# A change to a kernel

A Trainium2 kernel in raw Bass. Each change is traced through the code before it is run; then its result is given, and at the end why.

## The inputs

The reference program's inputs, by name, type and shape:

~~~text
x: float32 [8, 256, 128]
ctx_1024: float32 [8, 64, 128]
mask_SxS2_if1: int32 [256, 64]
mask_BxS2_bk0: bool [8, 64]
L0_xattn_w_sim: float32 [384]
L0_xattn_b_sim: float32 [1]
L0_xattn_W_qv: float32 [512, 128]
L0_xattn_b_qv: float32 [128]
L0_ffn_gate_w: float32 [128, 8]
L0_ffn_gate_b: float32 [8]
L0_ffn_w1: float32 [8, 128, 512]
L0_ffn_b1: float32 [8, 512]
L0_ffn_w2: float32 [8, 512, 128]
L0_ffn_b2: float32 [8, 128]
L1_xattn_Wq: float32 [128, 128]
L1_xattn_bq: float32 [128]
L1_xattn_Wk: float32 [128, 128]
L1_xattn_bk: float32 [128]
L1_xattn_Wv: float32 [128, 128]
L1_xattn_bv: float32 [128]
L1_xattn_Wo: float32 [128, 128]
L1_xattn_bo: float32 [128]
L1_ffn_bn_gamma: float32 [128]
L1_ffn_bn_beta: float32 [128]
L1_ffn_w_q: float32 [2048, 128]
L1_ffn_keys_p: float32 [8, 32, 2, 128]
L1_ffn_down: float32 [8192, 128]
L1_ffn_up: float32 [8192, 128]
L2_xattn_q_w: float32 [128, 128]
L2_xattn_q_b: float32 [128]
L2_xattn_kv_w: float32 [128, 256]
L2_xattn_kv_b: float32 [256]
L2_xattn_proj_w: float32 [128, 128]
L2_xattn_proj_b: float32 [128]
L2_ffn_router_w0: float32 [128, 32]
L2_ffn_wg0: float32 [32, 128, 64]
L2_ffn_wu0: float32 [32, 128, 64]
L2_ffn_wd0: float32 [32, 64, 128]
L2_ffn_router_w1: float32 [128, 32]
L2_ffn_wg1: float32 [32, 128, 64]
L2_ffn_wu1: float32 [32, 128, 64]
L2_ffn_wd1: float32 [32, 64, 128]
L3_xattn_Wq: float32 [128, 1024]
L3_xattn_bq: float32 [1024]
L3_xattn_Wk: float32 [128, 1024]
L3_xattn_bk: float32 [1024]
L3_xattn_Wv: float32 [128, 1024]
L3_xattn_bv: float32 [1024]
L3_xattn_Wo: float32 [1024, 128]
L3_xattn_bo: float32 [128]
L3_xattn_ln_gamma: float32 [128]
L3_xattn_ln_beta: float32 [128]
L3_ffn_gate_w: float32 [64, 128]
L3_ffn_gate_bias: float32 [64]
L3_ffn_We_gate: float32 [64, 128, 64]
L3_ffn_We_up: float32 [64, 128, 64]
L3_ffn_We_down: float32 [64, 64, 128]
L3_ffn_Ws_gate: float32 [128, 64]
L3_ffn_Ws_up: float32 [128, 64]
L3_ffn_Ws_down: float32 [64, 128]
~~~

## The kernel

This version passes the check below. Parts that the changes do not touch are left out, as marked.

~~~python
from contextlib import ExitStack
import concourse.bass as bass
from concourse import mybir
F32 = mybir.dt.float32
F32R = mybir.dt.float32r
BF16 = mybir.dt.bfloat16
I32 = mybir.dt.int32
U32 = mybir.dt.uint32
U8 = mybir.dt.uint8
ALU = mybir.AluOpType
ACT = mybir.ActivationFunctionType
AX = mybir.AxisListType
# ... lines 13 to 26 left out
E2, E3, FH = 32, 64, 64
# ... lines 28 to 31 left out
class Tally:
    def __init__(self, eng, sem):
        self.eng, self.sem, self.n = eng, sem, 0
# ... lines 35 to 70 left out
class Core:
    def __init__(self, nc, ctx, dram):
        self.nc, self.ctx, self.dram = nc, ctx, dram
        self.own_sems, self.last_sems = [], []
        self.offset = {}
        def sb(name, shape, dt=F32):
            self.offset[name] = nc.sbuf_base
            return ctx.enter_context(nc.sbuf_tensor(name, shape, dt))
        self.X = sb("X", [P, NT, D])
        self.XN = sb("XN", [P, NT, D])
        self.XT = sb("XT", [P, T])
        self.RA = sb("RA", [P, 12288])
        self.RB = sb("RB", [P, 16384])
        self.RC = sb("RC", [P, 8448])
        self.RW = sb("RW", [P, 4096])
        self.identf = sb("identf", [P, P])
        self.identb = sb("identb", [P, P], BF16)
        self.RD = sb("RD", [P, 3584])
        self.head16 = sb("head16", [P, H])
        self.head8 = sb("head8", [P, H // 2])
        self.vmask = sb("vmask", [P, 2, 32])
        self.iota = sb("iota", [P, E2])
        self.before = sb("before", [P, G3 * G3])
        self.gates = sb("gates", [P, 2 * E2 + E3])
        self.eps = sb("eps", [P, 1])
        self.root = sb("root", [P, TPB])
        self.aggr = sb("aggr", [P, NT, 2])
        self.cols = sb("cols", [P, NCOLS])
        self.rows = sb("rows", [P, NROWS])
        self.ctxT = sb("ctxT", [P, B * C])
        self.stats = sb("stats", [P, NT, 6])
        self.mom = sb("mom", [P, 8, NT])
        self.region = {"RA": self.RA, "RB": self.RB, "RC": self.RC, "RD": self.RD}
        self.PS = ctx.enter_context(nc.psum_tensor("PS", [P, 8, BLK], F32))
        self.PB = self.PS[:].bitcast(BF16)
    def rounded(self, name, region, at, width, partitions=P):
        return self.nc.alloc_sbuf_tensor_at(name, [partitions, width], F32R, offset=self.offset[region] + 4 * at)[:]
    def sem(self, name):
        self.own_sems.append(self.nc.alloc_semaphore(name=name))
        return self.own_sems[-1]
    def lasting_sem(self, name):
        return self.ctx.enter_context(self.nc.semaphore(name))
# ... lines 113 to 122 left out
def over(ap, axis, n):
    ap = ap.unsqueeze(axis)
    shape = list(ap.shape)
    shape[axis] = n
    return ap.broadcast_to(shape)
class Norm:
    def __init__(self, k, name, src, turn=True, counted=False):
        self.k, self.src, self.turn = k, src, turn
        self.counted = counted
        self.var_ready = k.sem(f"{name}_var_ready")
        self.std_ready = k.sem(f"{name}_std_ready")
        self.xn_ready = k.sem(f"{name}_xn_ready")
        self.xt_turned = k.sem(f"{name}_xt_turned")
        self.xt_ready = k.sem(f"{name}_xt_ready")
def count_tile(dve, k, src, t, added, n, paced):
    dve.wait_ge(added, n)
    if paced is not None and not isinstance(n, int):
        dve.sem_inc(paced, 1)
    return dve.bn_stats(k.stats[:, t, :], src[:, t, :])
def norm_vector(dve, k, nm, own, loaded=None, between=None):
    st, mom = k.stats, k.mom
    mean2, dif, m2, difsq, var, mean, std, rstd = (mom[:, j, :] for j in range(8))
    if not nm.counted:
        for t in range(NT):
            if loaded and t % TPB == 0:
                dve.wait_ge(loaded[t // TPB], 16)
            own.mark(dve.bn_stats(st[:, t, :], nm.src[:, t, :]))
        own.wait()
    own.mark(dve.tensor_tensor(mean2, st[:, :, 1], st[:, :, 4], ALU.add))
    own.mark(dve.tensor_tensor(dif, st[:, :, 1], st[:, :, 4], ALU.subtract))
    own.settle(dve.tensor_tensor(m2, st[:, :, 2], st[:, :, 5], ALU.add))
# ... lines 154 to 163 left out
def norm_scalar(act, k, nm, first=None, high=None):
    act.wait_ge(nm.var_ready, 1)
    act.activation(k.mom[:, 6, :], k.mom[:, 4, :], ACT.Sqrt, bias=k.eps[:, 0:1],
# ... lines 167 to 175 left out
class SplitNorm(Norm):
    def __init__(self, k, name, src, region, at, counted=False):
        super().__init__(k, name, src, counted=counted)
        self.XH, self.XL = k.rounded(f"{name}_x_high", region, at, T), k.rounded(f"{name}_x_rest", "XN", 0, T)
        self.xh_ready, self.xl_ready = k.sem(f"{name}_xh_ready"), k.sem(f"{name}_xl_ready")
# ... lines 181 to 235 left out
def loads(sp, k):
# ... lines 237 to 240 left out
    sp.dma_start(k.gates[:, 0:2 * E2], dram["router2"]).then_inc(k.small_loaded, 16)
    sp.dma_start(k.gates[:, 2 * E2:], dram["gw3"]).then_inc(k.small_loaded, 16)
# ... lines 243 to 256 left out
    sp.dma_start(k.RC[:, 3584:4608], dram["up"]).then_inc(k.keys_loaded, 16)
# ... lines 258 to 284 left out
class Pieces:
    def __init__(self, k, name, region, at, pieces, rows=P):
        self.pieces = []
        for n, (width, rest_region, rest_at) in enumerate(pieces):
            self.pieces.append((k.region[region][0:rows, at:at + width],
                                k.rounded(f"{name}_high{n}", region, at, width, rows),
                                k.rounded(f"{name}_rest{n}", rest_region, rest_at, width, rows)))
            at += width
    def cut(self, at, width):
        for piece in self.pieces:
            if at < piece[0].shape[1]:
                return tuple(a[:, at:at + width] for a in piece)
            at -= piece[0].shape[1]
    def pair(self, at, width=P):
        return self.cut(at, width)[1:]
class Split:
    def __init__(self, k, name):
        self.rounded, self.subtracted = k.sem(f"{name}_rounded"), k.sem(f"{name}_subtracted")
        self.ready, self.paced = k.sem(f"{name}_parts_split"), k.sem(f"{name}_paced")
# ... lines 304 to 306 left out
    def subtract(self, pool, n, span):
        whole, high, rest = span
        pool.wait_ge(self.rounded, n + 1)
        pool.sem_inc(self.paced, 1)
        pool.tensor_tensor(rest, whole, rest, ALU.subtract).then_inc(self.subtracted, 1)
    def finish(self, act, n, span):
        whole, high, rest = span
        act.wait_ge(self.subtracted, n + 1)
        act.sem_inc(self.paced, 1)
# ... lines 316 to 319 left out
def similarity_attention(k):
    nc, PS, RB = k.nc, k.PS, k.RB
# ... lines 322 to 358 left out
    with nc.Block() as block:
# ... lines 360 to 450 left out
            for m, span in enumerate(early_spans):
                early.finish(act, m, span)
            for m, span in enumerate(later_spans):
                later.finish(act, m, span)
        @block.tensor
        def _(pe):
            keep_busy(pe, k, HC, 16)
            norm_tensor(pe, k, nm)
            pe.wait_ge(w_ready, 1)
            for t in range(NT):
                b = t // 2
                if t % TPB == 0:
                    pe.wait_ge(nm.xt_ready, t // TPB + 1)
                pe.matmul(sim_ps[:, t, :], k.XT[:, bass.ts(t, P)], R[:, bass.ts(b, C)], start=True, stop=False)
                mm = pe.matmul(sim_ps[:, t, :], w2b, k.ctxT[:, bass.ts(b, C)], start=False, stop=True)
            mm.then_inc(sim_ready, 1)
            keep_busy(pe, k, HC, 10)
            pe.wait_ge(max_ready, 1)
            for j in range(2):
                mm = pe.transpose(PS[0:B, MT, bass.ts(j, P)], q2[:, j, :], k.identf[:])
            mm.then_inc(mt_ready, 1)
            keep_busy(pe, k, HC, 22)
            pe.wait_ge(a_ready, 1)
            for t in range(NT):
                mm = pe.transpose(PS[0:C, t // TPB, bass.ts(t % TPB, P)], sim[:, t, :], k.identf[:])
                if t % TPB == TPB - 1:
                    mm.then_inc(at_turned, 1)
            pe.wait_ge(batt_ready, 1)
            for j in range(2):
                mm = pe.transpose(PS[:, BC, bass.ts(j, B)], batt[:, bass.ts(j, P)], k.identf[0:B, 0:B])
            mm.then_inc(bc_turned, 1)
            pe.wait_ge(k.l0x_loaded, 32)
            for b in range(B):
                pe.wait_ge(at_ready, b // 2 + 1)
                mm = pe.matmul(PS[:, b // 2, bass.ts(b % 2, S)], k.ctxK[:, b, :], AT[:, bass.ts(b, S)],
                               start=True, stop=True)
                if b % 2:
                    mm.then_inc(hq_done, 1)
            pe.wait_ge(bc_ready, 1)
            for b in range(B):
                for j in range(2):
                    mm = pe.matmul(PS[:, HC, b:b + 1], k.XN[:, 2 * b + j, :], bcol[:, j, b:b + 1],
                                   start=(j == 0), stop=(j == 1))
            mm.then_inc(hc_done, 1)
            for q in range(NB):
                if q == NB - 1:
                    pe.wait_ge(w14_ready, 1)
                pe.wait_ge(hq_ready, q + 1)
                tiles = range(TPB * q, TPB * (q + 1))
                o = [PS[:, 4 + q, bass.ts(t % TPB, P)] for t in tiles]
                for t in tiles:
                    pe.matmul(o[t % TPB], HQ[:, bass.ts(t, P)], k.Wqv[:, 1, :], start=(t % TPB == 0), stop=False,
                              skip_group_check=True)
                    pe.matmul(o[t % TPB], F3[:, bass.ts(t, P)], k.Wqv[:, 2, :], start=False, stop=False,
                              skip_group_check=True)
                pe.wait_ge(w14_ready, 2 * q + 2)
                for t in tiles:
                    mm = pe.matmul(o[t % TPB], k.XT[:, bass.ts(t, P)], w14[:, t // 2, :], start=False, stop=True,
# ... lines 509 to 518 stand in the diff
    pe.matmul(out, wh, xl, start=False, stop=False)
    return pe.matmul(out, wl, xh, start=False, stop=stop)
class Ahead(Split):
    def __init__(self, k, name, pieces, width, loaded, count):
        super().__init__(k, name)
        self.pieces, self.width, self.loaded, self.count = pieces, width, loaded, count
    def span(self, i, r):
        return tuple(a[:, bass.ts(i, self.width)] for a in self.pieces[r])
class Later(Split):
    def __init__(self, k, name, first, jobs, needs):
        super().__init__(k, name)
        self.first, self.jobs, self.needs = first, jobs, needs
    def need(self, pe, what, c):
        if (what, c) in self.needs:
            pe.wait_ge(self.ready, self.needs[what, c])
class Experts:
    GATE, UP, ACC, TURN = 0, 2, 6, 7
    def __init__(self, k, name, passes, func, nm, ring, later=None, parts=False, rest_at=None, by_block=False, lag=3, early=(), pick_at=0):
        self.k, self.passes, self.func, self.parts = k, passes, func, parts
        self.nm, self.XH, self.XL, self.later = nm, nm.XH, nm.XL, later
        self.by_block, self.early = by_block, early
        self.early_spread, self.picked = k.sem(f"{name}_early_spread"), k.sem(f"{name}_picked")
        self.pick = k.RB[:, pick_at:pick_at + P * len(early)]
        region, at = ring
        self.ring = [k.region[region][:, at + BLK * n:at + BLK * (n + 1)] for n in range(SLOTS)]
        self.gate_ready = k.sem(f"{name}_gate_ready")
        self.acted = k.sem(f"{name}_acted")
        self.up_ready = k.sem(f"{name}_up_ready")
        self.multiplied = k.sem(f"{name}_multiplied")
        self.spread_loaded = [k.sem(f"{name}_spread_loaded{n}") for n in range(SLOTS)]
        self.weighted = k.sem(f"{name}_weighted")
        self.rounded = k.sem(f"{name}_hid_rounded")
        self.hidden_ready = k.sem(f"{name}_hidden_ready")
        self.down_done = k.sem(f"{name}_down_done")
        self.acc_read = k.sem(f"{name}_acc_read")
        self.out_turned = k.sem(f"{name}_out_turned")
        self.out_added = k.sem(f"{name}_out_added")
        self.paced, self.paced_count = k.sem(f"{name}_paced"), k.sem(f"{name}_paced_count")
        self.K = len(passes[0])
        self.gates = 2 if passes[0][0].up is not None else 4
        self.M = [k.RW[:, bass.ts(1 + n, BLK)] for n in range(2)]
        self.OT = k.RW[:, bass.ts(3, BLK)]
        self.lag = lag
        self.even = self.K // 4 * 4
        self.HID, self.HIGH, self.REST = [], [], []
        high = k.rounded(f"{name}_hid_high", "RB", 0, 5 * BLK)
        rest_at = rest_at or [5 * BLK + n * BLK for n in range(5)]
        rest = [k.rounded(f"{name}_hid_rest{n}", "RB", at, BLK) for n, at in enumerate(rest_at)]
        for c in range(self.K):
            slot = c % 4 if c < self.even else 4
            self.HID.append(k.RW[:, bass.ts(4 + (slot + 2) % 4 if slot < 4 else 0, BLK)])
            self.HIGH.append(high[:, bass.ts(slot, BLK)])
            self.REST.append(rest[slot])
        self.no, self.last, n = [], {}, -1
        for c, st in enumerate(passes[0]):
            n += st.spread is not None and st.fresh
            self.no.append(n)
            if st.spread is not None:
                self.last[n] = c
        self.KS = n + 1
# ... lines 579 to 585 left out
    def gate_user(self, j, c):
        return self.bank_user(j, c) if self.gates == 2 else self.slot_user(j, c)
# ... lines 588 to 593 left out
    def spread_steps(self):
        return [(g, i, c, n) for g, steps in enumerate(self.passes) for i in range(NB)
                for c, n in enumerate(self.no) if steps[c].spread is not None and steps[c].fresh]
    def blocks(self, eng, block):
        if self.parts:
            for g, steps in enumerate(self.passes):
                for i in range(NB):
                    block(g * NB + i, i, g, steps, steps if i else self.passes[max(g - 1, 0)])
            return
        for g, steps in enumerate(self.passes):
            before = self.passes[max(g - 1, 0)]
            block(g * NB, 0, g, steps, before)
            with eng.Fori(1, NB) as i:
                block(i + g * NB, i, g, steps, steps)
def j_first(j):
    return isinstance(j, int) and j == 0
def spread_early(pe, e, r):
    rows = r.WT.shape[0]
    pe.wait_ge(r.wt_ready, 1)
    pe.wait_ge(e.picked, len(e.early))
    for n, bank in enumerate(e.early):
        first, count = e.passes[0][e.last[n]].spread
        pe.matmul(e.k.PS[:, bank, :], e.pick[0:rows, bass.ts(n, P)], r.WT[:, 0:BLK], start=True, stop=True).then_inc(e.early_spread, 1)
def make_pick(dve, e):
    for n in range(len(e.early)):
        first, count = e.passes[0][e.last[n]].spread
        dve.tensor_copy(e.pick[:, bass.ts(n, P)].rearrange("p (f e) -> p f e", e=count),
                        over(e.k.identf[:, first:first + count], 1, P // count)).then_inc(e.picked, 1)
def store_early(act, e):
    for n, bank in enumerate(e.early):
        act.wait_ge(e.early_spread, n + 1)
        act.activation(e.ring[n], e.k.PS[:, bank, :], ACT.Copy).then_inc(e.spread_loaded[n], 16)
def wait_user(eng, sem, count):
    if count is not None:
        eng.wait_ge(sem, count)
def experts_tensor(pe, e, r, extra=None, late=None):
    k, K, PS = e.k, e.K, e.k.PS
    def down(j, c, st):
        pe.wait_ge(e.hidden_ready, j * K + c + 1)
        rows = slice(0, st.rows)
        product3(pe, PS[:, e.ACC, :], st.down, (e.HIGH[c][rows, :], e.REST[c][rows, :]),
                 start=(c == 0 and extra is None), stop=(c == K - 1)).then_inc(e.down_done, 1)
    def turn():
        for r in range(TPB):
            mm = pe.transpose(PS[:, e.TURN, bass.ts(r, P)], e.OT[:, bass.ts(r, P)], k.identf[:])
        mm.then_inc(e.out_turned, 1)
    def block(j, i, g, steps, before):
        first = isinstance(j, int) and j == 0
        if e.by_block:
            pe.wait_ge(e.nm.xl_ready, j + 1)
        elif first:
            pe.wait_ge(e.nm.xl_ready, NB)
        if e.later and isinstance(i, int) and i == 0 and g > 0:
            e.later.need(pe, "pass", g)
        x = (e.XH[:, bass.ts(i, BLK)], e.XL[:, bass.ts(i, BLK)])
        for c, st in enumerate(steps):
            wait_user(pe, e.weighted, e.gate_user(j, c))
            if first and e.later:
# ... lines 652 to 659 stand in the diff
                product3(pe, PS[0:st.rows, e.UP + c % 2, :], st.up, x, True, True).then_inc(e.up_ready, 1)
            if first and c == 0 and e.parts and not e.by_block:
                r.turn(pe, 0)
            if first and c == 1 and not e.by_block:
                if not e.parts:
                    route_turn(pe, k, r)
                if e.early:
                    spread_early(pe, e, r)
            if e.parts and j + 1 < NB and c == r.TURNED:
                r.turn(pe, j + 1)
            if c >= e.lag:
                if c == e.lag and known(j, 1):
                    pe.wait_ge(e.acc_read, j)
                if c == e.lag and first and not e.parts:
                    pe.wait_ge(r.wt_ready, NB)
                if c == e.lag and extra is not None:
                    pe.sem_inc(e.paced, 1)
                    extra(pe, i)
                if first and e.later:
                    e.later.need(pe, "down", c - e.lag)
                down(j, c - e.lag, steps[c - e.lag])
            elif known(j, 1):
                down(j - 1, K - e.lag + c, before[K - e.lag + c])
            if c == e.lag + 1 and known(j, 1):
                turn()
            if late:
                late(j, c)
    e.blocks(pe, block)
    last = len(e.passes) * NB - 1
    for c in range(K - e.lag, K):
        down(last, c, e.passes[-1][c])
    pe.wait_ge(e.acc_read, last + 1)
    turn()
def experts_scalar(act, e, r, late=None):
    PS, K = e.k.PS, e.K
    def copy_sum(blocks):
        act.wait_ge(e.down_done, blocks * K)
        act.activation(e.OT, PS[:, e.ACC, :], ACT.Copy).then_inc(e.acc_read, 1)
    def round_hidden(j, c, st):
        act.wait_ge(e.weighted, j * K + c + 1)
        wait_user(act, e.down_done, e.slot_user(j, c))
        act.activation(e.HIGH[c][0:st.rows, :], e.HID[c][0:st.rows, :], ACT.Copy).then_inc(e.rounded, 1)
    def block(j, i, g, steps, before):
        for c, st in enumerate(steps):
            if c == e.lag and known(j, 1):
                copy_sum(j)
            act.wait_ge(e.gate_ready, j * K + c + 1)
            gate = PS[0:st.rows, e.GATE + c % e.gates, :]
            act.activation(gate, gate, e.func, bias=st.bias).then_inc(e.acted, 1)
            if isinstance(j, int) and j == 0 and c == 1 and not e.by_block:
                if not e.parts:
                    route_store(act, e.k, r)
                elif not e.early:
                    r.store(act, 0)
                if e.early:
                    store_early(act, e)
            if e.parts and j + 1 < NB and c == r.STORED:
                r.store(act, j + 1)
            if c >= 1:
                round_hidden(j, c - 1, steps[c - 1])
            elif known(j, 1):
                round_hidden(j - 1, K - 1, before[K - 1])
            job = e.job(j, i, g, c)
            if job:
                e.later.round(act, job[1])
            job = e.job(j, i, g, c - 2)
            if job:
                e.later.finish(act, *job)
            if late:
                late(j, c)
    e.blocks(act, block)
    round_hidden(len(e.passes) * NB - 1, K - 1, e.passes[-1][K - 1])
    copy_sum(len(e.passes) * NB)
def experts_vector(dve, e, count=True, late=None):
    k, PS, K = e.k, e.k.PS, e.K
    place = lambda slots, c, st: slots[c][0:st.rows, :]
    def add_sum(block, i):
        dve.wait_ge(e.out_turned, block)
        x = k.X[:, bass.ts(i, TPB), :].rearrange("p t d -> p (t d)")
        dve.tensor_tensor(x, x, PS[:, e.TURN, :], ALU.add).then_inc(e.out_added, 1)
    def count_block(blocks, i):
        if count:
            for r in range(TPB):
                count_tile(dve, k, k.X, i * TPB + r, e.out_added, blocks, e.paced_count)
    def block(j, i, g, steps, before):
        for c, st in enumerate(steps):
            m = j * K + c
            rows = slice(0, st.rows)
            factor, n = None, e.no[c]
# ... lines 749 to 758 stand in the diff
                    dve.tensor_tensor(product, factor, up, ALU.mult).then_inc(e.multiplied, 1)
                dve.wait_ge(e.multiplied, m + 1)
                factor = product
            dve.wait_ge(e.acted, m + 1)
            wait_user(dve, e.hidden_ready, e.slot_user(j, c))
            dve.tensor_tensor(place(e.HID, c, st), factor, PS[rows, e.GATE + c % e.gates, :],
                              ALU.mult).then_inc(e.weighted, 1)
            if late:
                late(j, c)
            if c == e.lag + 2 and known(j, 1):
                add_sum(j, i - 1 if known(i, 1) else NB - 1)
            if c == e.lag + 3 and g == len(e.passes) - 1 and known(i, 1):
                count_block(j, i - 1)
    e.blocks(dve, block)
    last = len(e.passes) * NB - 1
    add_sum(last + 1, NB - 1)
    count_block(last + 1, NB - 1)
def experts_sync(sp, e, r, between=None):
    k = e.k
    if e.parts:
        r.keep(sp, 0)
    else:
        for q in range(NB):
            sp.wait_ge(r.wt_ready, q + 1)
            sp.dma_start(r.kept[:, bass.ts(q, BLK)], r.WT[:, bass.ts(q, BLK)]).then_inc(r.kept_ready[q], 16)
    for at, (g, i, c, n) in enumerate(e.spread_steps()):
        if e.parts and g == 0 and i + 1 < NB and c == r.KEPT:
            r.keep(sp, i + 1)
        if g == 0 and n == 0:
            sp.wait_ge(r.kept_ready[i], 16)
        if at < len(e.early):
            continue
        if at >= SLOTS:
            j, m = divmod(at - SLOTS, e.KS)
            sp.wait_ge(e.weighted, j * e.K + e.last[m] + 1)
        first, count = e.passes[g][c].spread
        rows = over(r.kept[first:first + count, bass.ts(i, BLK)], 0, P // count)
        sp.dma_start(e.ring[n % SLOTS], rows).then_inc(e.spread_loaded[n % SLOTS], 16)
        if between and n == 9:
            between(g * NB + i)
def experts_gpsimd(pool, e, late=None):
    def block(j, i, g, steps, before):
        for c, st in enumerate(steps):
            pool.wait_ge(e.rounded, j * e.K + c + 1)
            wait_user(pool, e.down_done, e.slot_user(j, c))
            hid, high, rest = (slots[c][0:st.rows, :] for slots in (e.HID, e.HIGH, e.REST))
            pool.tensor_tensor(rest, hid, high, ALU.subtract).then_inc(e.hidden_ready, 1)
            job = e.job(j, i, g, c + 1)
            if job:
                e.later.subtract(pool, *job)
            if late:
                late(j, c)
    e.blocks(pool, block)
class Route:
    LOGITS, TURN = 4, 4
    def __init__(self, k, name, experts, groups):
        self.k, self.E, self.G, self.R = k, experts, groups, NT * groups
        n = NT * groups * experts
        RB = k.RB
        self.rows = lambda at: RB[:, at:at + n].rearrange("p (r e) -> p r e", e=experts)
        self.L, self.W, self.T1, self.T2 = (self.rows(at) for at in (0, 1024, 2048, 3072))
        self.top = RB[:, 5632:5632 + 8 * self.R].rearrange("p (r j) -> p r j", j=8)
        self.at = RB[:, 5888:5888 + 8 * self.R].bitcast(U32).rearrange("p (r j) -> p r j", j=8)
        self.z = RB[:, 6144:6144 + self.R]
        self.rz = RB[:, 6208:6208 + self.R]
        self.WT = RB[0:groups * experts, 6272:6272 + T]
        self.kept = k.nc.dram_tensor(f"{name}_kept", (groups * experts, T), F32, kind="Internal").ap()
        self.kept_ready = [k.sem(f"{name}_kept_ready{q}") for q in range(NB)]
        self.logits_ready = k.sem(f"{name}_logits_ready")
        self.shifted = k.sem(f"{name}_route_shifted")
        self.exped = k.sem(f"{name}_route_exped")
        self.w_ready = k.sem(f"{name}_w_ready")
        self.w_turned = k.sem(f"{name}_w_turned")
        self.wt_ready = k.sem(f"{name}_wt_ready")
        self.logits = k.PS[:, self.LOGITS:self.LOGITS + 2, :].rearrange("p a f -> p (a f)")[:, 0:n]
def route_logits(pe, k, r, nm, gate, b, apart=False):
    w = r.G * r.E
    pe.wait_ge(nm.xt_ready, b + 1)
    for t in range(TPB * b, TPB * (b + 1)):
        at = t * w + (BLK - TPB * w if apart and b else 0)
        mm = pe.matmul(r.logits[:, at:at + w], k.XT[:, bass.ts(t, P)], gate, start=True, stop=True)
    if apart or b == NB - 1:
        mm.then_inc(r.logits_ready, 1)
def route_top2(dve, k, r, own, bias, renormalise):
    dve.wait_ge(r.logits_ready, 1)
    lg = r.logits.rearrange("p (r e) -> p r e", e=r.E)
    if bias is None:
        own.settle(dve.tensor_copy(r.L, lg))
    else:
        own.settle(dve.tensor_tensor(r.L, lg, over(bias, 1, r.R), ALU.add))
# ... lines 849 to 883 left out
def gelu_experts(k):
    nm, r = SplitNorm(k, "l0f", k.X, "RB", 8320, counted=True), Route(k, "l0f", E0, 1)
    w1, w2 = k.l0f_weights
    steps = [Step(w1.pair(c * P), None, w2.pair(c * P), bias=k.col("b1_0", c), spread=(c // K0, 1),
                  fresh=(c % K0 == 0))
             for c in range(E0 * K0)]
    ex = Experts(k, "l0f", [steps], ACT.Gelu, nm, ("RD", 0), lag=4)
# ... lines 891 to 918 left out
class KeyProducts:
    PARTS = {NT - 2: (0, 7), NT - 1: (7, 12), NT: (12, 2 * NH)}
    BANK = 0
    def __init__(self, k):
        self.k = k
        self.w_q = k.RC[:, 0:2048].rearrange("p (n d) -> p n d", n=2 * NH)
        self.keysT = k.RC[:, 2048:2560].rearrange("p (n c) -> p n c", n=2 * NH)
        self.Wf = k.RC[:, 4608:5120]
        self.wf_ready = k.sem("l1f_wf_ready")
# ... lines 928 to 938 left out
def narrow_attention(k, n, wa, mask, per_tile, before=None, ahead=None, products=None):
    nc, PS, RB = k.nc, k.PS, k.RB
# ... lines 941 to 959 left out
    TURN, PV, OUT, KB = 4, 6, 7, 7
# ... lines 961 to 965 left out
    with nc.Block() as block:
# ... lines 967 to 972 left out
        def _(dve):
# ... lines 974 to 983 left out
            for u in range(2):
                for a in range(2):
                    rows, cols = slice(C * a, C * a + C), slice(8 * (2 * u + a), 8 * (2 * u + a) + 8)
                    bias = bv[rows, :].rearrange("p (t e) -> p t e", t=4)[:, :, cols]
                    dve.tensor_tensor(V[rows, :, :, u, cols], v_ps[rows, :, :, cols], over(bias, 1, B),
# ... lines 989 to 1021 left out
        def _(act):
            act.preload_act_table(ACT.Sqrt)
            act.wait_ge(nm.var_ready, 1)
            act.activation(k.mom[:, 6, :], k.mom[:, 4, :], ACT.Sqrt, bias=k.eps[:, 0:1],
# ... lines 1026 to 1028 left out
            for h in range(H // 4):
                act.activation(Kh[:, :, h, :], PS[:, KB, :].rearrange("p (b c) -> p b c", b=B), ACT.Identity,
                               bias=masked_bk[:, h:h + 1], scale=k.head8[:, h:h + 1]).then_inc(k_placed, 1)
# ... lines 1032 to 1034 left out
            def store_q(q):
                act.wait_ge(q_ready, q + 1)
                act.activation(QT[:, bass.ts(q, BLK)], PS[:, q, :], ACT.Identity,
                               bias=k.col(f"bq{n}")).then_inc(q_stored, 1)
# ... lines 1039 to 1154 left out
def product_keys(k):
    nc, PS, RA, RB, RC = k.nc, k.PS, k.RA, k.RB, k.RC
# ... lines 1157 to 1165 left out
    up = RC[:, 3584:4608].rearrange("p (n c) -> p n c", n=8)
# ... lines 1167 to 1183 left out
    with nc.Block() as block:
        @block.vector
        def _(dve):
# ... lines 1187 to 1198 left out
            def picks(n, r):
                dve.wait_ge(s_stored, n + 1)
                dve.sem_inc(paced, 1)
# ... lines 1202 to 1206 left out
                dve.sem_inc(paced, 1)
# ... lines 1208 to 1243 left out
        def _(act):
# ... lines 1245 to 1247 left out
            act.activation(bstd[:, 0:1], mv[:, 1:2], ACT.Sqrt, bias=k.eps[:, 0:1]).then_inc(bn_std, 1)
# ... lines 1249 to 1252 left out
            def batch_normed(n, r):
                if known(n, 2):
                    act.wait_ge(s_ready, n - 1)
                act.activation(xb[r], k.XT[:, bass.ts(n, P)], ACT.Identity, bias=shift[:, 0:1],
# ... lines 1257 to 1298 left out
        def _(pe):
# ... lines 1300 to 1307 left out
            def halves(n, r, z=None):
                pe.wait_ge(xb_ready, n + 1)
                if z is not None:
# ... lines 1311 to 1319 left out
            def output(n, r):
# ... lines 1321 to 1323 left out
                for c in range(8):
                    mm = pe.matmul(PS[:, OUT, 0:D], M[r][:, bass.ts(c, P)], up[:, c, :],
# ... lines 1326 to 1353 left out
def attention_2(k):
# ... lines 1355 to 1360 left out
    n = 3 * E2 * FH
# ... lines 1362 to 1365 left out
class BlockRoute(Route):
# ... lines 1367 to 1369 left out
    def __init__(self, k, name):
        super().__init__(k, name, E2, 2)
        self.n = TPB * self.G
        rows = lambda a: a.rearrange("p (r e) -> p r e", e=self.E)
        self.W, self.L = rows(k.XT[:, 0:NT * 2 * E2]), rows(k.XT[:, NT * 2 * E2:2 * NT * 2 * E2])
        self.T1, self.T2 = rows(k.RB[:, 5120:5376]), rows(k.RB[:, 5376:5632])
        self.most = k.RB[:, 6176:6176 + self.R]
        self.W0, self.L0 = rows(k.RB[:, 0:256]), rows(k.RB[:, 256:512])
        self.logits = k.PS[:, 4:7, :].rearrange("p a f -> p (a f)")
        self.l_ready = k.sem(f"{name}_l_ready")
# ... lines 1380 to 1407 left out
        elif piece in (2, 3):
# ... lines 1409 to 1444 left out
def silu_experts(k):
    nm, r = SplitNorm(k, "l2f", k.X, "RB", 8320, counted=True), BlockRoute(k, "l2f")
    n = E2 * FH
# ... lines 1448 to 1458 left out
    for g, w in enumerate((k.l2f_first, second)):
        passes.append([Step(*(w.pair(m * n + c * P) for m in range(3)), spread=(E2 * g + 2 * c, 2))
# ... lines 1461 to 1463 left out
    with k.nc.Block() as block:
# ... lines 1465 to 1511 left out
        def _(pe):
            norm_tensor(pe, k, nm, behind=lambda b: route_logits(pe, k, r, nm, k.gates[:, 0:2 * E2], b, apart=True))
            experts_tensor(pe, ex, r)
class StaggeredNorms:
    TURN = (7, 4, 4, 4)
    def __init__(self, k, region, at):
        self.k = k
        self.XH = k.rounded("l3f_x_high", region, at, T)
        self.XL = k.rounded("l3f_x_rest", "XN", 0, T)
        s = lambda what: k.sem(f"l3f_{what}")
        self.post_var, self.post_root = s("post_var_ready"), s("post_root_ready")
        self.post_scaled, self.beta_added, self.post_added = s("post_scaled"), s("beta_added"), s("post_added")
        self.var, self.root = s("var_ready"), s("root_ready")
        self.xn_ready, self.xt_turned = s("xn_ready"), s("xt_turned")
        self.xt_ready, self.xh_ready, self.xl_ready = s("xt_ready"), s("xh_ready"), s("xl_ready")
# ... lines 1527 to 1544 left out
    def scale(self, act, src, q):
        for t in range(TPB * q, TPB * (q + 1)):
            mm = act.activation(self.k.XN[:, t, :], src[:, t, :], ACT.Identity, bias=self.k.mom[:, 5, t:t + 1],
# ... lines 1548 to 1591 left out
class GroupedRoute(Route):
# ... lines 1593 to 1597 left out
    def __init__(self, k, name):
        super().__init__(k, name, E2, 2)
        n = TPB * E3
        self.W = [k.RB[:, 11072 + n * q:11072 + n * (q + 1)] for q in range(NB)]
        self.L = [k.XT[:, 2 * n * q:2 * n * q + n] for q in range(NB)]
        self.T1, self.T2 = k.RB[:, 10240:10496], k.RB[:, 10496:10752]
        self.top = k.RB[:, 10752:10784].rearrange("p (t j) -> p t j", j=8)
        self.z, self.rz = k.RB[:, 10784:10788], k.RB[:, 10788:10792]
        self.small = k.RB[:, 10816:10816 + 8 * TPB * G3].rearrange("p (n g) -> p n g", n=8)
        self.WT = k.RA[0:E3, 5376:7424]
        self.unsquashed = k.sem(f"{name}_unsquashed")
        self.logits = [k.PS[:, 7 if q == 0 else 5, 0:n] for q in range(NB)]
    def score(self, pe, nm, gate, q):
# ... lines 1611 to 1614 left out
        for t in range(TPB):
            mm = pe.matmul(self.logits[q][:, bass.ts(t, E3)], self.k.XT[:, bass.ts(TPB * q + t, P)], gate, start=True,
# ... lines 1617 to 1647 left out
        elif piece in (2, 4):
# ... lines 1649 to 1680 left out
            own.settle(dve.tensor_tensor(T1, T1, T2, ALU.not_equal))
        elif piece == 19:
            own.settle(dve.tensor_tensor(W, W, T1, ALU.mult))
        elif piece == 20:
            own.settle(dve.tensor_reduce(z, tokens(W), AX.X, ALU.add))
        elif piece == 21:
            own.settle(dve.tensor_scalar(z, z, 1e-20, None, ALU.add))
            own.settle(dve.reciprocal(rz, z))
            own.settle(dve.tensor_scalar(rz, rz, 2.5, None, ALU.mult))
        elif piece == 22:
            dve.tensor_tensor(tokens(W), tokens(W), over(rz, 2, E3), ALU.mult).then_inc(r.w_ready, 1)
    def turn(self, pe, q):
        pe.wait_ge(self.w_ready, q + 1)
        for t in range(TPB):
            mm = pe.transpose(self.k.PS[0:E3, self.BANK[q], bass.ts(t, P)],
                              self.W[q][:, bass.ts(t, E3)], self.k.identf[:])
        mm.then_inc(self.w_turned, 1)
    def store(self, act, q):
        act.wait_ge(self.w_turned, q + 1)
        act.activation(self.WT[:, bass.ts(q, BLK)], self.k.PS[0:E3, self.BANK[q], :],
                       ACT.Copy).then_inc(self.wt_ready, 1)
    def keep(self, sp, q):
        sp.wait_ge(self.wt_ready, q + 1)
        sp.dma_start(self.kept[:, bass.ts(q, BLK)], self.WT[:, bass.ts(q, BLK)]).then_inc(self.kept_ready[q], 16)
def attention_3_and_experts(k):
    nc, PS, RA, RB, RW = k.nc, k.PS, k.RA, k.RB, k.RW
    nm, sn, r = Norm(k, "l3x", k.X, counted=True), StaggeredNorms(k, "RB", 8192), GroupedRoute(k, "l3f")
    s = lambda what: k.sem(f"l3x_{what}")
    vec, biased = s("vector"), s("biased")
    folded, rest_made = s("query_weights_folded"), s("rest_made")
    k_ready, k_stored = s("k_ready"), s("k_stored")
    m_ready, m_stored = s("m_ready"), (s("m_stored_scalar"), s("m_stored_vector"))
    v_ready, v_stored, vw_ready, vw_stored = s("v_ready"), s("v_stored"), s("vw_ready"), s("vw_stored")
    score_ready, shifted = s("score_ready"), s("shifted")
    exped, summed, normed, p_turned, p_stored = s("exped"), s("summed"), s("normed"), s("p_turned"), s("p_stored")
    out_ready, out_added = s("out_ready"), s("out_added")
    wq, wk, wv, wo = (RA[:, bass.ts(n, 1024)].rearrange("p (c m) -> p c m", c=8) for n in range(4))
    KT = RB[:, 0:4096].rearrange("p (c n) -> p c n", c=8)
    VT = RB[:, 4096:8192].rearrange("p (c n) -> p c n", c=8)
    VW = RB[:, 8192:16384].rearrange("p (b j d) -> p b j d", b=B, d=D)
    VW_unit = RB[:, 8192:16384].rearrange("p (b h i f) -> p b i h f", b=B, h=2, i=2)
    MK = [RA[:, 4096:8192].rearrange("p (c n) -> p c n", c=8), KT]
    SS = [RA[:, 1024:2048], RA[:, 0:1024], RW[:, 0:HC], RW[:, HC:2 * HC]]
    PT = [RW[:, 2 * HC:3 * HC], RA[:, 2048:3072]]
    top, tot, rec = ([RW[:, at + H * r:at + H * (r + 1)] for r in range(4)] for at in (3584, 3648, 3712))
    rest = RW[:, 3776:3777]
    TURN, OUT = 4, 6
    pair = lambda n: PS[:, n:n + 2, :].rearrange("p a f -> p (a f)")
    score, turn_ps = [pair(0), pair(2)], pair(TURN)
    shared = range(NT // 2 + 1, NT // 2 + 5)
    vw_ps, out_ps = PS[:, TURN:TURN + 2, 0:2 * D], [PS[:, OUT + (t % 2 if t not in shared else 0), 0:D] for t in range(NT)]
    heads = lambda a: a.rearrange("p (h c) -> p h c", c=C)
    k.l3f_first = Pieces(k, "l3f_first", "RC", 0, [(3584, "RA", 8192), (3584, "RD", 0)])
    ahead = Ahead(k, "l3f_first", [k.l3f_first.cut(at, 1792) for at in range(0, 7168, 1792)], 448, k.l3f_loaded, 80)
    n = E3 * FH
    tail = Pieces(k, "l3f_tail", "RC", 7168, [(1024, "RA", 0)])
    down = Pieces(k, "l3f_down", "RB", 4096, [(n, "RA", 1024)])
    own_in = Pieces(k, "l3f_own_in", "RC", 2 * n, [(2 * FH, "RA", 5120)])
# ... lines 1739 to 1745 stand in the diff
    number = {c: m + 1 for m, c in enumerate(at_step)}
    needs = {("down", 0): 1, ("down", 8): 2, ("down", 12): 3, ("down", 16): 4, ("down", 20): 5, ("in", 24): 6,
             ("down", 24): 7, ("in", 28): 8, ("down", 28): 9, ("in", 32): 11}
    def jobs(j, i, g, c):
        return (number[c], at_step[c]) if isinstance(j, int) and j == 0 and c in at_step else None
    later = Later(k, "l3f_later", [down.cut(0, 1024)], jobs, needs)
    out_stored = k.lasting_sem("out_stored")
    ex = Experts(k, "l3f", [steps], ACT.Silu, sn, ("RB", 12288), later, parts=True,
                 rest_at=[14336, 14848, 15360, 15872, 2560], by_block=True)
    gps = k.sem("l3f_gpsimd")
    gate_w = k.gates[:, 2 * E2:2 * E2 + E3]
    with nc.Block() as block:
        @block.sync
        def _(sp):
            sp.wait_ge(k.keys_loaded, 64)
            sp.wait_ge(k.att_loaded, 64)
            sp.dma_start(k.RC[:, 0:4096], k.dram["wg3"]).then_inc(k.l3f_loaded, 16)
            sp.dma_start(k.RC[:, 4096:8192], k.dram["wu3"]).then_inc(k.l3f_loaded, 16)
            sp.dma_start(k.RC[:, 8192:8256], k.dram["wgs3"]).then_inc(k.l3f_loaded, 16)
            sp.dma_start(k.RC[:, 8256:8320], k.dram["wus3"]).then_inc(k.l3f_loaded, 16)
            sp.dma_start(k.RC[0:FH, 8320:8448], k.dram["wds3"]).then_inc(k.l3f_loaded, 16)
            sp.wait_ge(vw_ready, 2 * B)
            sp.dma_start(k.RB[:, 4096:8192], k.dram["wd3"]).then_inc(k.l3d_loaded, 16)
            ov = k.out.rearrange("b (j p) d -> p (b j) d", p=P)
            def store(q):
                sp.wait_ge(ex.out_added, q + 1)
                tiles = slice(TPB * q, TPB * (q + 1))
                sp.dma_start(ov[:, tiles, :], k.X[:, tiles, :]).then_inc(out_stored, 16)
            def store_last(j):
                if j >= 1:
                    store(j - 1)
            sp.wait_ge(out_added, 12)
            experts_sync(sp, ex, r, between=store_last)
            store(NB - 1)
            sp.wait_ge(out_stored, 16 * NB)
        @block.vector
        def _(dve):
            own = Tally(dve, vec)
            def fold_queries():
                dve.wait_ge(k.l3x_loaded, 64)
                own.settle(dve.tensor_tensor(wq[:, :, 1:D], wq[:, :, 1:D], over(wq[:, :, 0], 2, D - 1),
                                             ALU.subtract))
                at, _ = COLS["bq3"]
                dve.tensor_copy(wq[:, :, 0], k.cols[:, at:at + 8]).then_inc(folded, 1)
                dve.tensor_scalar(rest, k.identf[:, 0:1], -1.0, 1.0, ALU.mult, ALU.add).then_inc(rest_made, 1)
            norm_vector(dve, k, nm, own, between=fold_queries)
            for c in range(8):
                dve.wait_ge(m_ready, c + 1)
                dve.tensor_copy(MK[1][:, c, :], PS[:, 3 + 2 * (c % 2), :]).then_inc(m_stored[1], 1)
            dve.wait_ge(nm.xt_turned, NB)
            dve.wait_ge(nm.xn_ready, NT)
            dve.tensor_tensor(k.XN[:], k.XN[:], over(k.row("bo3"), 1, NT), ALU.add).then_inc(biased, 1)
            def add_out(t):
                dve.wait_ge(out_ready, t + 1)
                if t == 0:
                    dve.wait_ge(biased, 1)
                dve.tensor_tensor(k.XN[:, t, :], k.XN[:, t, :], out_ps[t], ALU.add).then_inc(out_added, 1)
            def total(t):
# ... lines 1804 to 1855 left out
        def _(act):
            act.wait_ge(nm.var_ready, 1)
            act.activation(k.mom[:, 6, :], k.mom[:, 4, :], ACT.Sqrt, bias=k.eps[:, 0:1],
# ... lines 1859 to 1863 left out
            for c in range(8):
                act.wait_ge(k_ready, c + 1)
                act.activation(KT[:, c, :], PS[:, 6 + c % 2, :], ACT.Identity,
                               bias=k.col("bk3", c)).then_inc(k_stored, 1)
# ... lines 1868 to 1871 left out
            for q in range(NB):
                act.wait_ge(nm.xt_turned, q + 1)
                act.activation(k.XT[:, bass.ts(q, BLK)], PS[:, q, :], ACT.Identity, bias=k.identf[:, 0:1],
                               scale=rest).then_inc(nm.xt_ready, 1)
            def store_v(c):
                act.wait_ge(v_ready, c + 1)
                act.activation(VT[:, c, :], PS[:, 4 + c % 4, :], ACT.Identity,
                               bias=k.col("bv3", c)).then_inc(v_stored, 1)
# ... lines 1880 to 2088 left out
def layouts(v):
# ... lines 2090 to 2092 left out
    pairs = lambda w: c(w.reshape(-1, 2, D, FH).transpose(2, 0, 3, 1).reshape(D, -1))
    pairs_down = lambda w: c(w.reshape(-1, 2, FH, D).transpose(2, 1, 0, 3).reshape(P, -1))
# ... lines 2095 to 2113 left out
    a["up"] = c(v["L1_ffn_up"][:NE].reshape(NE // P, P, D).transpose(1, 0, 2).reshape(P, NE // P * D))
# ... lines 2115 to 2140 left out
def kernel(**inputs):
# ... lines 2142 to 2148 left out
    for name, a in arrays.items():
        dram[name] = nc.dram_tensor(f"in_{name}", a.shape, _mybir.dt.from_np(a.dtype), kind="ExternalInput").ap()
# ... lines 2151 to 2154 left out
~~~

## The check

Each version is built for the chip and then run in the instruction-level simulator with its race detector on. The run must end, and the outputs must be finite and agree with the reference within bounds. A version can fail by a data race, a semaphore race, a deadlock, NaN or inf, wrong values, a read of memory that it has not written, or a refusal by the build. The simulator fills memory that was never written with NaN and refuses most reads of bytes that still belong to an earlier tile. The race detector takes semaphore waits and drains, with what follows from them, as order. Queue order serves between TensorE's matmuls and transposes, except in the row-tile case below; on another engine it does not order a compute instruction's write after an earlier compute instruction's read, whatever the distance. It also counts as data races, when nothing orders them, two engines on one PSUM bank and 32-partition quadrant, reads included; two matmuls from different row tiles of one tiling mode into one bank and quadrant; and two Pool instructions in which different Q7 cores both read or both write the same 16 partitions, the cores being counted from each operand's start partition. A wait on an engine's compute instruction covers its earlier compute instructions. Most reads of SBUF or PSUM bytes last written under another tensor's name are refused, padding included.

## Change 1, to the kernel above

~~~diff
--- before.py
+++ after.py
@@ -509,10 +509,11 @@
                                    skip_group_check=True)
                 mm.then_inc(out_done, 1)
 class Step:
-    def __init__(self, gate, up, down, bias=0.0, spread=None, fresh=True):
+    def __init__(self, gate, up, down, bias=0.0, spread=None, fresh=True, stacked=False):
         self.gate, self.up, self.down, self.bias = gate, up, down, bias
         self.spread, self.fresh = spread, fresh
-        self.rows = gate[0].shape[1]
+        self.stacked = stacked
+        self.rows = down[0].shape[0]
 def product3(pe, out, w, x, start, stop):
     (wh, wl), (xh, xl) = w, x
     pe.matmul(out, wh, xh, start=start, stop=False)
@@ -652,8 +653,11 @@
                 e.later.need(pe, "in", c)
             if st.rows < P:
                 pe.sem_inc(e.paced, 1)
-            product3(pe, PS[0:st.rows, e.GATE + c % e.gates, :], st.gate, x, True, True).then_inc(e.gate_ready, 1)
-            if st.up is not None:
+            both = st.gate[0].shape[1]
+            product3(pe, PS[0:both, e.GATE + c % e.gates, :], st.gate, x, True, True).then_inc(e.gate_ready, 1)
+            if st.stacked:
+                pe.sem_inc(e.up_ready, 1)
+            elif st.up is not None:
                 wait_user(pe, e.multiplied, e.bank_user(j, c))
                 if st.rows < P:
                     pe.sem_inc(e.paced, 1)
@@ -749,10 +753,12 @@
             if st.spread is not None:
                 dve.wait_ge(e.spread_loaded[n % SLOTS], j * (16 * e.KS // SLOTS) + 16 * (n // SLOTS + 1))
                 factor = e.ring[n % SLOTS]
-            if st.up is not None:
-                dve.wait_ge(e.up_ready, m + 1)
+            if st.up is not None or st.stacked:
+                dve.wait_ge(e.gate_ready if st.stacked else e.up_ready, m + 1)
                 wait_user(dve, e.weighted, e.bank_user(j, c))
                 up, product = PS[rows, e.UP + c % 2, :], e.M[c % 2][rows, :]
+                if st.stacked:
+                    up = PS[st.rows:2 * st.rows, e.GATE + c % e.gates, :]
                 if factor is None:
                     dve.tensor_copy(product, up).then_inc(e.multiplied, 1)
                 else:
@@ -1739,7 +1745,7 @@
     own_down = Pieces(k, "l3f_own_down", "RC", 2 * n + 2 * FH, [(D, "RA", 5248)], FH)
     pair = lambda at: k.l3f_first.pair(at) if at < 7168 else tail.pair(at - 7168)
     steps = [Step(pair(c * P), pair(n + c * P), down.pair(c * P), spread=(2 * c, 2)) for c in range(2 * PAIRS)]
-    steps.append(Step(own_in.pair(0, FH), own_in.pair(FH, FH), own_down.pair(0)))
+    steps.append(Step(own_in.pair(0, 2 * FH), None, own_down.pair(0), stacked=True))
     at_step = {2: down.cut(1024, 512), 4: down.cut(1536, 512), 7: down.cut(2048, 512), 10: down.cut(2560, 512),
                13: tail.cut(0, 512), 16: down.cut(3072, 512), 19: tail.cut(512, 512), 22: down.cut(3584, 512),
                25: own_in.cut(0, 2 * FH), 28: own_down.cut(0, D)}
~~~

### Trace

1. The hunks in order.
 - `Step`: adds `stacked`. `rows` now comes from `down[0].shape[0]` instead of `gate[0].shape[1]`.
 - `experts_tensor`: the gate product writes `PS[0:both, e.GATE + c % e.gates, :]`. A stacked step skips the up product and issues `pe.sem_inc(e.up_ready, 1)`.
 - `experts_vector`: a stacked step waits on `gate_ready` and reads `up` from partitions `st.rows:2 * st.rows` of the gate bank.
 - `attention_3_and_experts`: the last step has `own_in.pair(0, 2 * FH)`, no `up`, and `stacked=True`.

2. `rows` for every step. In the pair steps of l3f, `down.pair(c * P)` is cut from a `Pieces` with 128 rows, so `rows` is 128 as before. The gelu and silu steps use `w2.pair(c * P)` and `w.pair(m * n + c * P)`; the gelu gate is 128 wide and the silu pairs default to width P. The rows of their `Pieces` are built in omitted lines. The own step has `own_down` built with `FH`, so `rows` is 64, equal to its old gate width. `self.gates` reads `passes[0][0].up`, a pair step, so it stays 2.

3. Do the stacked weights hold gate then up? `n` is 64 * 64 = 4096, so `own_in` starts at RC 8192 with width 128. The sync queue loads `wgs3` to RC 8192:8256 and `wus3` to 8256:8320. `cut(0, 128)` returns columns 0:128 of the high and rest tensors in one piece. Columns 0:64 make gate partitions 0:63 and columns 64:128 make up partitions 64:127. The layout agrees with the reads.

4. Are all 128 columns split before step 32? Job `25: own_in.cut(0, 2 * FH)` covers both halves, and `("in", 32): 11` asks for eleven finished jobs: the first one plus the ten in `at_step`. The same wait covers `own_down`. The rounded tensors are read under the names they were written under.

5. Operand legality. `product3` gets a stationary operand [128, 128], a moving operand [128, 512] and an output of 512 fp32 columns, one bank. The Vector copy takes PSUM partitions 64:128 to SBUF `e.M[0][0:64]`. It has one PSUM input, starts on a quadrant boundary and has 64 lanes on both sides. The Trainium skill's SBUF page takes an operand's partitions from dim 0, which is what these slices do.

6. Bank 0 in step 32 (`c % 2 == 0`). ACT does Silu in place on `PS[0:64, 0, :]` after `gate_ready`. DVE may read `PS[64:128, 0, :]` at the same moment. Is that a bank conflict? Quadrants 0 and 1 belong to ACT, 2 and 3 to DVE; the check counts one bank and one quadrant, and the PSUM page of the Trainium skill reports such pairs clean. DVE's later multiply reads partitions 0:64 after `acted`, so ACT has finished by then.

7. Write after read on quadrants 2 and 3 of bank 0. Before step 32 PE runs `wait_user(pe, e.weighted, e.gate_user(j, c))`. The body of `bank_user` is omitted. The old pair steps already filled all 128 partitions of bank 0, so step 30's multiply is the same last reader of every quadrant. In the next block, c = 0 again takes bank 0 and already had to follow step 32's multiply. That multiply stands behind `dve.wait_ge(e.multiplied, m + 1)`, which is raised by the copy from partitions 64:128. A wait on the `weighted` of step 32 therefore covers the new read too.

8. Counts with K = 33. `gate_ready` rises once per step. `multiplied` rises once per step, in step 32 from `tensor_copy(product, up)`, since the own step has `spread=None`. `up_ready` reaches 33 at the end of block 0 through the added increment, so block 1 step 0 waits for 34 and gets it from its own up product. Middle block 2, step 5: m = 71, the wait is 72, and 2 * 33 + 6 = 72. In the last block the final increment reaches 132 and no printed wait needs it. No deadlock follows from these counts.

9. Can `pe.sem_inc(e.up_ready, 1)` overtake the up product of step 31? DVE waits 32 there in block 0. Before the increment PE queues down(28), which waits on `hidden_ready` 29, and gate 32 with its `weighted` wait. The PSUM page of the Trainium skill warns that a sequencer-only increment may fire while a matmul is in flight. The `hidden_ready` wait concerns step 28, so it does not prove that the up product of step 31 is complete. If `sem_inc` is executed that way, count 32 could be reached by 31 products plus this increment. That would be a semaphore race, and DVE could read bank 3 too soon.

10. How far does that go? Step 30's `weighted` would not close it, and `gate_user` rests on omitted lines. The check says queue order serves between TensorE instructions and that a wait on an engine's compute instruction covers its earlier compute instructions. The increment stands after the up product of step 31 on the same engine. If it is treated as an instruction of that queue, it follows in order. The printed lines do not show which instruction `sem_inc` emits; the existing uses raise `paced`, for which no printed wait exists. This suspicion stays open.

11. Scratch `M[0]`: DVE still runs `wait_user(dve, e.weighted, e.bank_user(j, c))` before the copy, on the same buffer and rows as before. In the next block, PE's write of up bank 2 at c = 0 waits on `multiplied` as before; the last reader there is now step 30, which is earlier. That wait is stronger than needed.

12. Weighing. Layout, splitting, quadrants, bank reuse and counts close. The riskiest new access is DVE's read of `PS[64:128, 0, :]`, ordered after the product by `dve.wait_ge(e.gate_ready if st.stacked else e.up_ready, m + 1)` and before reuse by `weighted`. The one possible failure is a semaphore race on `up_ready` from the bare increment, which depends on how that increment completes relative to earlier matmuls. A pass is expected, with moderate confidence.

Verdict before the run: it passes the check (chance of passing: 60 in 100).

### Result

The version failed with a semaphore race.

~~~text
SemaphoreRace: DVE (I-13026) waits for semaphore $223 l3f_up_ready >= 32, which can be met by PE (I-16722) (incremented it to 32) and also by PE (I-16734) (incremented it to 33): on hardware the wait may pass after either.
~~~

## Trying a fix

Step 9 found it: I-16722 is step 31's up product (32), I-16734 the bare `pe.sem_inc(e.up_ready, 1)` (33), unordered after it. Only real up products should count, so the repair drops the increment and counts 32 per block; waiting before it would only stall PE.

~~~diff
--- before.py
+++ after.py
@@ -558,4 +558,5 @@
         self.K = len(passes[0])
         self.gates = 2 if passes[0][0].up is not None else 4
+        self.ups = sum(st.up is not None for st in passes[0])
         self.M = [k.RW[:, bass.ts(1 + n, BLK)] for n in range(2)]
         self.OT = k.RW[:, bass.ts(3, BLK)]
@@ -656,7 +657,5 @@
             both = st.gate[0].shape[1]
             product3(pe, PS[0:both, e.GATE + c % e.gates, :], st.gate, x, True, True).then_inc(e.gate_ready, 1)
-            if st.stacked:
-                pe.sem_inc(e.up_ready, 1)
-            elif st.up is not None:
+            if st.up is not None:
                 wait_user(pe, e.multiplied, e.bank_user(j, c))
                 if st.rows < P:
@@ -755,5 +754,8 @@
                 factor = e.ring[n % SLOTS]
             if st.up is not None or st.stacked:
-                dve.wait_ge(e.gate_ready if st.stacked else e.up_ready, m + 1)
+                if st.stacked:
+                    dve.wait_ge(e.gate_ready, m + 1)
+                else:
+                    dve.wait_ge(e.up_ready, j * e.ups + c + 1)
                 wait_user(dve, e.weighted, e.bank_user(j, c))
                 up, product = PS[rows, e.UP + c % 2, :], e.M[c % 2][rows, :]
~~~

`up_ready` now rises only with up products, which finish in TensorE order. In block 1, step 0 waits for 33 and the 33rd up product supplies it; the last block ends at 128. In the silu experts `ups` equals K, so their counts stay; the gelu experts never wait there. The risk is a fault hidden so far, such as the Vector read of the gate bank's upper half, or a use of `up_ready` in left-out lines. Both seem small. Chance of passing: 87 in 100.

The patched version passed the check.

In the printed code only real up products now raise `up_ready`, and the check finds no race left; the patched version was not run on a chip. The patch cures the fault, adds no wait and gives up no part of the change. The try says that waiting before the increment "would only stall PE"; a wait of PE for step 31's product to complete, or for DVE to have passed its wait for 32, would also have ordered the increment. `j * e.ups + c + 1` holds only while every step without an up product stands after those with one.

## Why change 1 failed

The PSUM page of the Trainium skill decides it: semaphore operations are sequencer instructions, which wait for earlier matmuls to be dispatched and not to complete. An increment is a completion signal when it is attached to the matmul itself or to a drain; a bare one, with no wait for the matmul's completion or drain before it, is not. In the kernel before the change, `product3(...).then_inc(e.up_ready, 1)` gave the last step such an increment, and matmuls complete in program order.

A chip can be harmed (not run): DVE could read bank 3 while step 31's product is unfinished, giving wrong values or a PSUM collision.

The trace in hindsight. Step 10 went wrong. Step 9 had the race and named the right page; step 10 then left it open: "If it is treated as an instruction of that queue, it follows in order." It assumed that the check's sentences on TensorE queue order and on a wait covering earlier instructions reach a bare semaphore operation. The printed `pe.sem_inc(e.up_ready, 1)` is attached to no matmul. That was enough to expect this failure, though only the omitted body of `bank_user` could show that gate 32's `weighted` wait does not prevent it. The existing `paced` uses lend no support, since step 10 itself found no printed wait on that semaphore.

Step 8's counts are right, but totals do not show which increment meets a wait. Step 12 should have ranked the race as the failure.

To carry over. When a change replaces an increment attached to a matmul by a bare `sem_inc` to keep a count, check each earlier wait on that semaphore: the bare increment can arrive before the matmul ahead of it completes and stand in for it. It is safe where it is ordered after that wait, or after the increments that the wait counts.
